# A change to a kernel

A Trainium2 kernel in raw Bass. Each change is traced through the code before it is run; then its result is given, and at the end why.

## The inputs

From the reference program:

~~~python
kernel_name = 'mk_xattn_seq_d4_seqx_r4_45b73f'
~~~

The reference program's inputs, by name, type and shape:

~~~text
x: float32 [8, 512, 256]
ctx_1024: float32 [8, 512, 256]
mask_BxSxS2_bk0: bool [8, 512, 512]
mask_SxS_bk1: bool [512, 512]
L0_xattn_qn_w: float32 [256]
L0_xattn_qn_b: float32 [256]
L0_xattn_cn_w: float32 [256]
L0_xattn_cn_b: float32 [256]
L0_xattn_n2_w: float32 [256]
L0_xattn_n2_b: float32 [256]
L0_xattn_q_w: float32 [256, 256]
L0_xattn_kv_w: float32 [256, 512]
L0_xattn_proj_w: float32 [256, 256]
L0_xattn_proj_b: float32 [256]
L0_xattn_fc1_w: float32 [256, 1024]
L0_xattn_fc1_b: float32 [1024]
L0_xattn_fc2_w: float32 [1024, 256]
L0_xattn_fc2_b: float32 [256]
L1_xattn_ca_qw: float32 [256, 256]
L1_xattn_ca_qb: float32 [256]
L1_xattn_ca_kw: float32 [256, 256]
L1_xattn_ca_kb: float32 [256]
L1_xattn_ca_vw: float32 [256, 256]
L1_xattn_ca_vb: float32 [256]
L1_xattn_ca_ow: float32 [256, 256]
L1_xattn_ca_ob: float32 [256]
L1_xattn_sa_qw: float32 [256, 256]
L1_xattn_sa_qb: float32 [256]
L1_xattn_sa_kw: float32 [256, 256]
L1_xattn_sa_kb: float32 [256]
L1_xattn_sa_vw: float32 [256, 256]
L1_xattn_sa_vb: float32 [256]
L1_xattn_sa_ow: float32 [256, 256]
L1_xattn_sa_ob: float32 [256]
L1_xattn_w1: float32 [256, 1024]
L1_xattn_b1: float32 [1024]
L1_xattn_w2: float32 [1024, 256]
L1_xattn_b2: float32 [256]
L1_xattn_ln1_g: float32 [256]
L1_xattn_ln1_b: float32 [256]
L1_xattn_ln2_g: float32 [256]
L1_xattn_ln2_b: float32 [256]
L1_xattn_ln3_g: float32 [256]
L1_xattn_ln3_b: float32 [256]
L2_xattn_ln1_g: float32 [256]
L2_xattn_ln1_b: float32 [256]
L2_xattn_w_qkv: float32 [768, 256]
L2_xattn_w_prj1: float32 [256, 256]
L2_xattn_b_prj1: float32 [256]
L2_xattn_ln2_g: float32 [256]
L2_xattn_ln2_b: float32 [256]
L2_xattn_w_q: float32 [256, 256]
L2_xattn_w_kv: float32 [512, 256]
L2_xattn_w_prj2: float32 [256, 256]
L2_xattn_b_prj2: float32 [256]
L2_xattn_ln3_g: float32 [256]
L2_xattn_ln3_b: float32 [256]
L2_xattn_w_fc1: float32 [1024, 256]
L2_xattn_b_fc1: float32 [1024]
L2_xattn_w_fc2: float32 [256, 1024]
L2_xattn_b_fc2: float32 [256]
L3_xattn_wq: float32 [256, 1024]
L3_xattn_wk: float32 [256, 1024]
L3_xattn_wv: float32 [256, 1024]
L3_xattn_wo: float32 [1024, 256]
L3_xattn_norm_w: float32 [256]
~~~

## The kernel

This version passes the check below. Parts that the changes do not touch are left out, as marked.

~~~python
from contextlib import ExitStack
import numpy as np
import concourse.bass as bass
from concourse import mybir
P = 128
B = 8
S = 512
D = 256
C = D // P
T = S // P
H = 16
DH = D // H
DL = 64
# ... lines 14 to 16 left out
G = H // 4
STEPS = G * T
SLOTS = 2 * STEPS
NP = H // 2
# ... lines 21 to 29 left out
AX = mybir.AxisListType.X
STAGES = range(5)
OWN_KEYS = (2, 3)
MASKED = (0, 2)
CAUSAL = 3
BIASED = (1, 2)
MLP = (0, 2, 4)
def head(g, j):
# ... lines 38 to 62 stand in the diff
    def __init__(self, s, b, parity):
        self.s, self.b, self.parity = s, b, parity
class Body:
    def __init__(self, prev, cur, nxt, count_masks=False):
        self.prev, self.cur, self.nxt = prev, cur, nxt
# ... lines 68 to 84 stand in the diff
    def maxima(self):
        n, steps = LEADS[self.mlp] if self.cur is not None else 2 * STEPS, []
        for i, counts in enumerate(maxima_plan(self.mlp, self.out)):
            if self.cur is None and i < STEPS // 2:
# ... lines 89 to 91 left out
            for k in counts:
                pairs = range(n, n + k)
                n += k
                step.append([divmod(at, 2 * STEPS) for at in pairs if at < 2 * STEPS or self.nxt is not None])
            steps.append(tuple(step))
            if self.mlp and i == MLP_AFTER:
                n += IN_BLOCK
        return steps
    def at(self, slot):
        return [(who, u) for k, who, u in self.uses if k == slot]
def tail_extras(n, kt):
# ... lines 103 to 108 left out
    if kt == 1 and m == 5 and b + 1 < B:
        names += [f"x{b + 1}_{c}" for c in range(C)]
# ... lines 111 to 114 left out
    if kt >= 2 and m in (1, 2) and b:
        names.append(f"y{b - 1}_{2 * m + kt - 4}")
    if kt >= 2 and 3 <= m < 7 and b + 1 < B:
        names.append(f"v{b + 1}_{2 * m + kt - 8}")
    return names
TAIL_FIRST = [f"x0_{c}" for c in range(C)] + ["q0", "k0", "q1", "k1"] + [f"v0_{i}" for i in range(2 * T)] + ["m0"]
TAIL_END = [f"s{PAIRS - 1}"] + [f"y{B - 1}_{t}" for t in range(T)]
TAIL = TAIL_FIRST + [name for at in range(PAIRS * T) for name in tail_extras(*divmod(at, T))] + TAIL_END
TAIL_AT = {name: i for i, name in enumerate(TAIL)}
assert len(TAIL_AT) == len(TAIL)
class Place:
    def __init__(self, body, before, step=0, i=0):
        self.body, self.before, self.step, self.i = body, before, step, i
    def fills(self, who, use):
# ... lines 129 to 134 stand in the diff
        out.append((0, [(Body(s - 1 if s else None, s, s), B - 1, 0, 1)]))
        out.append((B // 2 - 1, [(Body(s, s, s), o - 1, o, o + 1) for o in (1, 2)]))
        out.append((0, [(Body(s, s, s + 1 if s < 4 else None, count_masks=s == 1), B - 2, B - 1, 0)]))
    out.append((0, [(Body(4, None, None), B - 1, None, None)]))
    return out
def with_leads(parts):
    bodies = [body for _, part in parts for body, *_ in part]
    for body, after in zip(bodies, bodies[1:]):
        body.out = LEADS[after.mlp]
    return parts
SCHEDULE = with_leads(schedule())
FILLS = sum(len(body.uses) * max(turns, 1) for turns, bodies in SCHEDULE for body, *_ in bodies)
# ... lines 147 to 149 left out
for _n in ("gc", "bc"):
    VECS[_n] = C
for _s in BIASED:
# ... lines 153 to 164 left out
N_QKV = 3 * C * D + D
N_WO = C * D + 2 * D
def reads(s):
    return 2 if s in (*MASKED, CAUSAL) else 1
def per_unit(s):
    mlp = 1 if s in MLP else 0
# ... lines 171 to 187 left out
def build(nc, x, ctx, ctxT, maskB, maskBT, maskS, maskST, vecs, wa, wm1, wm2, w5, eye, tri, triT, out):
    with ExitStack() as stack:
        def sb(name, shape, dt=F32):
            return stack.enter_context(nc.sbuf_tensor(name, shape, dt))
        def ps(name, shape):
            return stack.enter_context(nc.psum_tensor(name, shape, F32))
        def semaphore(name):
            return stack.enter_context(nc.semaphore(name))
        sem = {n: semaphore(n) for n in PER[0]}
        small_full = semaphore("small_full")
        small_read = semaphore("small_read")
# ... lines 199 to 202 left out
        qkv_in = semaphore("qkv_in")
# ... lines 204 to 222 left out
        tail_exp_done = semaphore("tail_exp_done")
        tail_pv_done = semaphore("tail_pv_done")
        tail_summed = semaphore("tail_summed")
        tail_o_scaled = semaphore("tail_o_scaled")
# ... lines 227 to 232 stand in the diff
                step = sum(len(body.uses) for body, *_ in bodies)
                def one_turn(i, before):
                    for body, *bs in bodies:
                        units = [None if st is None else Unit(st, 2 * i + o if turns else o, o % 2)
                                 for st, o in zip((body.prev, body.cur, body.nxt), bs)]
                        run(Place(body, before, step if turns else 0, i), *units)
                        before += len(body.uses)
                if turns:
                    with eng.Fori(0, turns) as i:
                        one_turn(i, before)
                else:
                    one_turn(0, before)
                before += step * max(turns, 1)
                yield before
            assert before == FILLS
# ... lines 248 to 255 left out
        xw = sb("xw", [P, T, D])
        xe = sb("xe", [P, T, D])
        xn = sb("xn", [P, T, D])
        hT = sb("hT", [P, C, S])
        cT = sb("cT", [P, C, S])
        gel = sb("gel", [P, FC, S])
        gel_flat = gel[:].rearrange("p m n -> p (m n)")
        stats = sb("stats", [P, 2, T, 6])
        mom = sb("mom", [P, 2, T, 2])
        var = sb("var", [P, 4, T])
        rstd = sb("rstd", [P, 2, T])
        eps = sb("eps", [P, 2, T])
        mhalf = sb("mhalf", [P, T])
        scratch = sb("scratch", [P, 16])
        parts = sb("parts", [P, 8 * S + P], BF16)
        low5 = sb("low5", [P, 2, 8 * S])
        out5 = sb("out5", [P, 2, 8 * S])
        V = sb("V", [P, 2, T, H, 32])
        probs = sb("probs", [P, 2, 4, S])
        oN = sb("oN", [P, 4, S])
        sums = sb("sums", [P, DL])
        rsum = sb("rsum", [P, 2, DL])
        nmb4 = sb("nmb4", [P, 2, T, P], BF16)
        pens = sb("pens_sb", [P, 2, T * S], BF16)
        valid = sb("valid", [P, S])
        valid64 = sb("valid64", [P, DL])
        vtmp = sb("vtmp", [P, S])
        Wqkv = sb("Wqkv", [P, N_QKV])
        Wo = sb("Wo", [P, N_WO])
        W1 = sb("W1", [P, C, FF])
        W2 = sb("W2", [P, FC, D])
        vec = sb("vec", [P, NVEC])
        v_row = Wqkv[:, 3 * C * D:]
        o_row, z_row = Wo[:, C * D:(C + 1) * D], Wo[:, (C + 1) * D:]
        ident = sb("ident", [P, P])
        identb = sb("identb", [P, P], BF16)
        onesb = sb("onesb", [P, P], BF16)
        onesf = sb("onesf", [P, DL])
        trib = sb("trib", [P, 2, P], BF16)
        tri_row = sb("tri_row", [P, S], BF16)
        trif = probs[:, 0, 0, 0:2 * P].rearrange("p (a n) -> p a n", a=2)
        Qf = low5[:, 0].rearrange("p (u a c n) -> p u a c n", u=2, a=2, c=C)
        Kf = low5[:, 1].rearrange("p (u a c n) -> p u a c n", u=2, a=2, c=C)
        Qb = out5[:, 0, 0:4 * S].bitcast(BF16).rearrange("p (u a c n) -> p u a c n", u=2, a=2, c=C)
        Kb = out5[:, 0, 4 * S:6 * S].bitcast(BF16).rearrange("p (u c n) -> p u c n", u=2, c=C)
# ... lines 301 to 304 left out
        cn = gel_flat[:, T * D:2 * T * D].rearrange("p (t d) -> p t d", t=T)
        hM = out5[:, 1, 4 * S:6 * S].rearrange("p (c n) -> p c n", c=C)
        oC, rB = oN[:, 0:C, :], oN[:, C:2 * C, :]
# ... lines 308 to 325 left out
        wq, wk, wv = (Wqkv[:, i * C * D:(i + 1) * C * D].rearrange("p (c n) -> p c n", c=C) for i in range(3))
        wo = Wo[:, 0:C * D].rearrange("p (c n) -> p c n", c=C)
        def v_(name, i=0):
            return vec[:, VCOL[name] + i:VCOL[name] + i + 1]
        def rows_of(j):
            return slice(32 * j, 32 * (j + 1))
        psS_both = ps("psS", [P, 2, S])
# ... lines 333 to 341 left out
        def _(sp):
            def tokens(a):
                return a.rearrange("(t p) d -> p t d", p=P)
            def at_row(a, u):
                a = a[u.b]
                return a if isinstance(u.b, int) else bass.AP(tensor=a.tensor, offset=sp.snap(a.offset), ap=a.ap)
            def store_outputs(u, g):
                sp.wait_ge(sem["o_out"], count("o_out", u, g + 1))
                sp.dma_start(o_mid[u.parity, g], oT[:, g % 2, :]).then_inc(sem[f"o_stored{g % 2}"], 16)
            def gather_outputs(u):
                for k in range(2):
                    sp.wait_ge(sem[f"o_stored{k}"], count(f"o_stored{k}", u, 32))
                strips = o_mid[u.parity].rearrange("g (j r) n -> g j r n", j=4)
                sp.dma_start(sums[:], strips[:, :, DH, :].rearrange("g j (q n) -> g j q n", n=DL)).then_inc(sem["sums_in"], 16)
                for c in range(C):
                    for a in range(2):
                        g = 2 * c + a
                        sp.dma_start(oC[DL * a:DL * (a + 1), c, :], strips[g, :, 0:DH, :]).then_inc(sem["o_in"], 16)
            def spread_recips(u):
                sp.wait_ge(sem["recip"], count("recip", u, PER[u.s]["recip"]))
                sp.dma_start(r_mid[u.parity].rearrange("g j (q n) -> (g j q) n", n=DL), rsum[:, 0, :]).then_inc(sem["recip_out"], 16)
                sp.wait_ge(sem["recip_out"], count("recip_out", u, 16))
                for c in range(C):
                    rows = r_mid[u.parity, 2 * c:2 * c + 2].rearrange("a j n -> (a j) n")
                    rows = bass.AP(tensor=rows.tensor, offset=rows.offset, ap=[list(rows.ap[0]), [0, DH], list(rows.ap[1])])
# ... lines 367 to 373 stand in the diff
                    src = tokens(at_row(x if nxt.s == 0 else x_mid, nxt))
                    if positive(n := count("normed", nxt, 0)):
                        sp.wait_ge(sem["normed"], n)
                    sp.dma_start(xw[:], src).then_inc(sem["x_in"], 16)
                if prev is not None:
                    src = tokens(at_row(x if prev.s == 0 else x_mid, prev))
                    if positive(n := count("x_out", prev, 0)):
                        sp.wait_ge(sem["x_out"], n)
                    sp.dma_start(xe[:], src).then_inc(sem["xe_in"], 16)
                if nxt is not None:
                    if nxt.s == 0:
                        src = tokens(at_row(ctx, nxt))
                        if positive(n := count("pens", nxt, 0)):
                            sp.wait_ge(sem["pens"], n)
                        sp.dma_start(cw, src).then_inc(sem["ctx_in"], 16)
# ... lines 389 to 400 stand in the diff
                    store_outputs(cur, 1)
                if prev is not None:
                    store(place, prev)
                if cur is not None:
                    store_outputs(cur, 2)
            for dst, src in ((vec[:], vecs), (ident[:], eye), (trif[:, 0], tri), (trif[:, 1], triT)):
                sp.dma_start(dst, src).then_inc(consts_in, 16)
            sp.dma_start(Wqkv[:], wa[0, :, 0:N_QKV]).then_inc(qkv_in, 16)
# ... lines 409 to 419 stand in the diff
                        sp.dma_start(Wo[:], wa[s, :, N_QKV:]).then_inc(wo_in, 16)
                    if s in (1, 3):
                        sp.dma_start(W1[:], wm1[(s + 1) // 2]).then_inc(wm_in, 16)
                        sp.dma_start(W2[:], wm2[(s + 1) // 2]).then_inc(wm_in, 16)
                    if s == 1:
                        for i, m in enumerate((maskS, maskST)):
                            sp.dma_start(masks[:, i, :].rearrange("p (t n) -> p t n", t=T),
                                         m.rearrange("(t p) n -> p t n", p=P)).then_inc(maskS_in, 16)
                if n == 6:
# ... lines 429 to 431 left out
                    copies = bass.AP(tensor=valid_mid.tensor, offset=valid_mid.offset, ap=[[0, H], [1, S]])
                    sp.dma_start(valid64[:], copies.rearrange("h (q n) -> h q n", n=DL)).then_inc(valid_in, 16)
            sp.wait_ge(sem["x_out"], AHEAD["x_out"] + 16 * B * 5)
            for b in range(B):
                if b >= 2:
                    sp.wait_ge(out_stored, 16 * (b - 1))
                sp.dma_start(x5[b % 2][:], tokens(x_mid[b])).then_inc(tail_x_in[b % 2], 16)
# ... lines 439 to 441 left out
                sp.dma_start(c5[b % 2], ctxT[b].rearrange("(c p) n -> p c n", p=P)).then_inc(tail_c_in[b % 2], 16)
                if b == 0:
                    for i, dst in enumerate((Wq5[:], Wk5, Wv5, Wo5)):
                        sp.dma_start(dst, w5[i].rearrange("p (c n) -> p c n", c=NP if i == 3 else C)).then_inc(w5_in, 16)
                if b >= 1:
                    name = f"y{b - 1}_{T - 1}"
                    sp.wait_ge(tail_small_read[tail_bank(name)], tail_fills(name) + 2)
                    sp.dma_start(tokens(out[b - 1]), x5[(b - 1) % 2][:]).then_inc(out_stored, 16)
            name = f"y{B - 1}_{T - 1}"
            sp.wait_ge(tail_small_read[tail_bank(name)], tail_fills(name) + 2)
            sp.dma_start(tokens(out[B - 1]), x5[(B - 1) % 2][:]).then_inc(out_stored, 16)
            sp.wait_ge(out_stored, 16 * B)
        @block.tensor
        def _(pe):
            def transposes(dst, c, src):
# ... lines 457 to 465 stand in the diff
                    for c in range(n):
                        last = nc.tensor.matmul(dst[:, i * D:(i + 1) * D], src[:, c, t * P:(t + 1) * P], w[:, c, :],
                                                start=c == 0, stop=c == n - 1)
                return last
            def max_scores(place, u, i, k, ahead):
                g, qt = divmod(i, T)
                c, a, q = g // 2, g % 2, u.parity
# ... lines 473 to 479 stand in the diff
                if positive(r := count("s_read", u, (2 * i + k) * reads(u.s))):
                    pe.wait_ge(sem["s_read"], r)
                for e in range(2):
                    j = 2 * (1 - k) + e
                    last = nc.tensor.matmul(psS[e][:, 0:n], Qb[rows_of(j), q, a, c, qt * P:(qt + 1) * P], Kb[rows_of(j), q, c, 0:n],
                                            start=True, stop=True)
                last.then_inc(sem["s_full"], 1)
            def exp_scores(place, u, i):
                g, kt = divmod(i, T)
                c, a, q = g // 2, g % 2, u.parity
                q0 = kt * P if u.s == CAUSAL else 0
                if kt == 0:
                    pe.wait_ge(small_read, place.fills("cur", f"m{g}") + 2 if g else place.start() + 1)
# ... lines 493 to 497 left out
                for j in range(4):
                    last = nc.tensor.matmul(psT[j][:, q0:S], Kf[rows_of(j), q, a, c, kt * P:(kt + 1) * P], Qf[rows_of(j), q, a, c, q0:S],
# ... lines 500 to 502 left out
                for j in range(4):
                    if u.s in MASKED:
                        last = nc.tensor.matmul(psT[j], identb[:], pens[:, 1, kt * S:(kt + 1) * S], start=False, stop=True)
                    if u.s == CAUSAL:
# ... lines 507 to 515 stand in the diff
                for j in range(4):
                    last = nc.tensor.matmul(psO[32 * j:32 * j + 32, q0:S], V[:, u.parity, kt, head(g, j), :],
                                            probs[:, i % 2, j, q0:S], start=kt == 0, stop=kt == T - 1)
                last.then_inc(sem["pv_done"], 1)
# ... lines 520 to 558 stand in the diff
                last.then_inc(small_full, 1)
            def hidden(place, u, m):
                if m >= 2:
                    pe.wait_ge(sem["f_read"], count("f_read", u, m - 1))
                for c in range(C):
                    if m == 0:
                        pe.wait_ge(small_read, place.fills("prev", f"h{c}") + 2)
                    last = nc.tensor.matmul(psT[m % 2], W1[:, c, m * P:(m + 1) * P], hM[:, c, :], start=c == 0, stop=c == C - 1)
                last.then_inc(sem["f_full"], 1)
            def from_hidden(place, u, t, part):
                if t == 0 and part == 0:
                    pe.wait_ge(sem["f_read"], count("f_read", u, FC))
                dst = psT[2] if t < 2 else small[:]
                for m in range(FC // 2 * part, FC // 2 * (part + 1)):
                    last = nc.tensor.matmul(dst[:, (t % 2) * D:(t % 2 + 1) * D], gel[:, m, t * P:(t + 1) * P], W2[:, m, :],
                                            start=m == 0, stop=m == FC - 1)
                if t == 1 and part:
                    last.then_inc(sem["z_full"], 1)
                if t == 3 and part:
                    last.then_inc(small_full, 1)
            def mlp(place, u, cur, nxt):
                def maximum_next(n):
                    if nxt is not None:
                        max_scores(place, nxt, n // 2, n % 2, True)
                if cur is not None:
                    pe.wait_ge(sem["exp_done"], count("exp_done", cur, 2 * (MLP_AFTER + 1)))
                for m in range(FC):
# ... lines 586 to 592 stand in the diff
                        maximum_next(FC + 2 * t + part)
            def body(place, prev, cur, nxt):
                units = (cur, nxt)
                def maxima(pairs):
                    for ahead, n in pairs:
# ... lines 598 to 604 stand in the diff
                        if after_mlp:
                            pe.wait_ge(sem["z_read"], count("z_read", prev, 1))
                        exp_scores(place, cur, i)
                    for owner, use in place.body.at(2 * i):
                        fill(place, owner, use, prev, cur, nxt)
# ... lines 610 to 618 stand in the diff
                        fill(place, owner, use, prev, cur, nxt)
                    maxima(after)
                    if place.body.mlp and i == MLP_AFTER:
                        mlp(place, prev, cur, nxt)
# ... lines 623 to 625 left out
            for n, _ in enumerate(walk(pe, body)):
# ... lines 627 to 631 left out
            def tail_fill(name):
                bank = tail_bank(name)
                dst = tail_small[bank]
                kind = name[0]
                i, part = (int(k) for k in (name[1:] + "_0").split("_")[:2])
# ... lines 637 to 670 left out
            def tail_max_scores(at):
                n, qt = divmod(at, T)
# ... lines 673 to 707 left out
            pe.wait_ge(small_read, FILLS + 1)
# ... lines 709 to 734 left out
        def _(act):
            def exponentials(u, i, pair):
                q0 = (i % T) * P if u.s == CAUSAL else 0
# ... lines 738 to 740 left out
                two = slice(2 * pair, 2 * pair + 2)
                nc.scalar.activation(probs[:, i % 2, two, q0:S], psT_all[:, two, q0:S], ACT.Exp, scale=float(DH) ** -0.5)\
                    .then_inc(sem["exp_done"], 1)
            def take_outputs(u, g):
                act.wait_ge(sem["pv_done"], count("pv_done", u, T * (g + 1)))
                if positive(k := count(f"o_stored{g % 2}", u, 16 * (g // 2))):
                    act.wait_ge(sem[f"o_stored{g % 2}"], k)
# ... lines 748 to 775 stand in the diff
            def gelus(u):
                for m in range(FC):
                    act.wait_ge(sem["f_full"], count("f_full", u, m + 1))
                    nc.scalar.activation(gel[:, m, :], psT[m % 2], ACT.Gelu, bias=v_(f"f{u.s}", m)).then_inc(sem["f_read"], 1)
            def body(place, prev, cur, nxt):
                for slot in range(SLOTS):
                    i, half = divmod(slot, 2)
                    if half == 0 and cur is not None:
                        exponentials(cur, i, 0)
                        exponentials(cur, i, 1)
                    for who, use in place.body.at(slot):
                        take(place, who, use, prev, cur, nxt)
                    if slot == 0 and prev is not None:
                        take_outputs(prev, G - 1)
                    if half == 0 and i % T == 0 and i and cur is not None:
                        take_outputs(cur, i // T - 1)
                    if nxt is not None and nxt.s == 0 and slot == MASKS_AT[place.body.mlp]:
                        act.wait_ge(sem["mask_in"], count("mask_in", nxt, 32))
                        if cur is not None:
                            act.wait_ge(sem["s_read"], count("s_read", cur, 2 * STEPS * reads(cur.s)))
# ... lines 796 to 809 left out
            def tail_take(name):
                kind = name[0]
                i, part = (int(k) for k in (name[1:] + "_0").split("_")[:2])
# ... lines 813 to 844 left out
        def _(dve):
# ... lines 846 to 863 left out
            def normalise(k, src, dst, tiles=range(T), centre=True):
                for t in tiles:
                    r = rstd[:, k, t:t + 1]
                    if centre:
                        last = nc.vector.tensor_scalar(dst[:, t, :], src[:, t, :], mom[:, k, t, 0:1], r, ALU.subtract, ALU.mult)
                    else:
                        last = nc.vector.tensor_scalar(dst[:, t, :], src[:, t, :], r, None, ALU.mult)
                return last
            def maximum(u, i, k):
                g, qt = divmod(i, T)
                n = (qt + 1) * P if u.s == CAUSAL else S
                row = MAX_ROW[g % 2] + DL * (1 - k)
                dve.wait_ge(sem["s_full"], count("s_full", u, 2 * i + k + 1))
                if reads(u.s) == 2:
                    penalty = tri_row[:, S - n:S] if u.s == CAUSAL else pens[:, 0, qt * S:(qt + 1) * S]
                    if u.s == 0 and i == 0 and k == 0:
                        dve.wait_ge(sem["pens"], count("pens", u, 1))
                    if positive(r := count("s_read", u, 2 * (2 * i + k))):
                        dve.wait_ge(sem["s_read"], r)
                    nc.vector.memset(scratch[:, 6:7], 0.0)
                    for e in range(2):
                        at = row + 32 * e
                        nc.vector.tensor_tensor_reduce(junk[:, e, 0:n], psS[e][:, 0:n], penalty, 1.0, -3.0e38,
                                                       ALU.add, ALU.max, nmb4[:, g % 2, qt, at:at + 1]).then_inc(sem["s_read"], 1)
                else:
                    nc.vector.tensor_reduce(nmb4[:, g % 2, qt, row:row + 33:32], psS_both[:, :, 0:n], AX, ALU.max)\
# ... lines 890 to 920 stand in the diff
                if kind == "w":
                    dve.wait_ge(small_read, place.fills(who, use) + 2)
                    nc.vector.tensor_scalar(vtmp[:], valid[:], 1.0, None, ALU.min).then_inc(valid_set, 1)
# ... lines 924 to 926 left out
                    nc.vector.tensor_tensor(valid[:], valid[:], vtmp[:], ALU.mult).then_inc(valid_set, 1)
            def reciprocals(u):
# ... lines 929 to 934 left out
                nc.vector.tensor_tensor(rsum[:, 0, :], rsum[:, 1, :], valid64[:], ALU.mult).then_inc(sem["recip"], 1)
            def take_hidden(place, u, k):
# ... lines 937 to 940 left out
                else:
                    dve.wait_ge(small_full, place.fills("prev", "z") + 1)
                xs = xe[:, 2 * k:2 * k + 2, :]
                nc.vector.tensor_tensor(xs, xs, src.rearrange("p (t n) -> p t n", t=2), ALU.add)\
                    .then_inc(small_read if k else sem["z_read"], 1)
            def between(place, slot, prev, nxt):
                mlp = place.body.mlp
                if nxt is not None:
                    if slot in X_STATS:
                        if slot == X_STATS[0]:
                            dve.wait_ge(sem["x_in"], count("x_in", nxt, 16))
                        before_attention(nxt, xw, 1, X_STATS.index(slot))
                    if slot == X_NORMALISE[0]:
                        dve.wait_ge(sem["rstd"], count("rstd", nxt, 1))
                        normalise(0, xw, xn, halves(0))
                    if slot == X_NORMALISE[1]:
                        normalise(0, xw, xn, halves(1)).then_inc(sem["normed"], 1)
                if nxt is not None and nxt.s == 0:
                    if slot in C_STATS[mlp]:
                        if slot == C_STATS[mlp][0]:
                            dve.wait_ge(sem["ctx_in"], count("ctx_in", nxt, 16))
                        before_attention(nxt, cw, 2, C_STATS[mlp].index(slot))
                    if slot == C_NORMALISE[mlp][0]:
                        dve.wait_ge(sem["rstd"], count("rstd", nxt, 2))
                        normalise(0, cw, cn, halves(0))
                    if slot == C_NORMALISE[mlp][1]:
                        normalise(0, cw, cn, halves(1)).then_inc(sem["normed"], 1)
                if prev is not None and slot == RECIP_AT:
# ... lines 969 to 975 stand in the diff
                        dve.wait_ge(sem["stats_m"], count("stats_m", prev, 1))
                        nc.vector.memset(scratch[:, 3:4], 0.0)
                        aggregate(1).then_inc(sem["moments_m"], 1)
                    if slot == MLP_NORMALISE[0]:
                        dve.wait_ge(sem["rstd_m"], count("rstd_m", prev, 1))
                        normalise(1, xe, xn, halves(0))
                    if slot == MLP_NORMALISE[1]:
                        normalise(1, xe, xn, halves(1)).then_inc(sem["normed_m"], 1)
            def mlp(place, u, nxt):
                for n in range(IN_BLOCK):
                    if nxt is not None:
                        maximum(nxt, n // 2, n % 2)
                    if n == 3 * IN_BLOCK // 4:
                        take_hidden(place, u, 0)
                take_hidden(place, u, 1)
            def body(place, prev, cur, nxt):
# ... lines 992 to 1011 left out
            nc.vector.memset(nmb4[:], 0.0).then_inc(consts_set, 1)
            nc.vector.memset(scratch[:, 2:3], 0.0).then_inc(sem["x_out"], AHEAD["x_out"])
            nc.vector.memset(scratch[:, 0:1], 0.0).then_inc(small_read, 1)
# ... lines 1015 to 1023 left out
            def tail_take(name):
                kind = name[0]
                i, part = (int(k) for k in (name[1:] + "_0").split("_")[:2])
# ... lines 1027 to 1031 left out
                if kind == "v":
                    nc.vector.tensor_copy(V5[i % 2][:, part // 2, S:2 * S], src[:]).then_inc(tail_small_read[bank], 1)
                elif kind == "y":
                    xs = x5[i % 2][:, part, :]
                    nc.vector.tensor_tensor(xs, xs, src[:, 0:D], ALU.add).then_inc(tail_small_read[bank], 1)
                else:
# ... lines 1038 to 1043 left out
                    nc.vector.tensor_tensor(o5[b % 2][:, m, :], psO5[i % 2], vtmp[:], ALU.mult).then_inc(tail_o_scaled, 1)
            def tail_maximum(at):
                n, qt = divmod(at, T)
                dve.wait_ge(tail_s_full, at + 1)
                nc.vector.tensor_reduce(nmb[n % 2][:, qt, 0:P:DL], psS_both[:], AX, ALU.max, negate=True).then_inc(tail_s_read, 1)
# ... lines 1049 to 1054 left out
            def tail_normalise(b):
                dve.wait_ge(tail_rstd, b + 1)
                normalise(0, x5[b % 2], xn, centre=False).then_inc(tail_normed, 1)
# ... lines 1058 to 1083 left out
        def _(pool):
            def rsqrt(u, n):
                pool.wait_ge(sem["moments"], count("moments", u, n))
                nc.gpsimd.tensor_tensor(var[:, 0, :], mom[:, 0, :, 1], eps[:, 0, :], ALU.add).then_inc(sem["variance"], 1)
                pool.wait_ge(sem["variance"], count("variance", u, n))
                nc.gpsimd.tensor_tensor(rstd[:, 0, :], var[:, 0, :], mhalf[:], ALU.pow).then_inc(sem["rstd"], 1)
            def rsqrt_mlp(u):
                pool.wait_ge(sem["moments_m"], count("moments_m", u, 1))
                nc.gpsimd.tensor_tensor(var[:, 3, :], mom[:, 1, :, 1], eps[:, 0, :], ALU.add).then_inc(sem["variance_m"], 1)
                pool.wait_ge(sem["variance_m"], count("variance_m", u, 1))
                nc.gpsimd.tensor_tensor(rstd[:, 1, :], var[:, 3, :], mhalf[:], ALU.pow).then_inc(sem["rstd_m"], 1)
            def bias_x(r):
                for t in range(T):
# ... lines 1097 to 1103 stand in the diff
                pool.wait_ge(sem["o_in"], count("o_in", u, 64))
                pool.wait_ge(sem["recip_in"], count("recip_in", u, 32))
                nc.gpsimd.tensor_tensor(oC, oC, rB, ALU.mult).then_inc(sem["o_scaled"], 1)
            def body(place, prev, cur, nxt):
                if nxt is not None:
                    rsqrt(nxt, 1)
                if prev is not None:
# ... lines 1111 to 1113 left out
                if prev is not None:
                    scale(prev)
                if nxt is not None and nxt.s == 0:
                    rsqrt(nxt, 2)
                if nxt is not None:
                    q_low(place, nxt, 0)
                if prev is not None and prev.s in MLP:
# ... lines 1121 to 1125 left out
            def tail_rsqrt(b):
                pool.wait_ge(tail_moments, b + 1)
                nc.gpsimd.tensor_tensor(var[:, 1, :], mom[:, 0, :, 0], mom[:, 0, :, 0], ALU.mult).then_inc(tail_variance, 1)
                pool.wait_ge(tail_variance, 3 * b + 1)
                nc.gpsimd.tensor_tensor(var[:, 2, :], mom[:, 0, :, 1], var[:, 1, :], ALU.add).then_inc(tail_variance, 1)
                pool.wait_ge(tail_variance, 3 * b + 2)
                nc.gpsimd.tensor_tensor(var[:, 0, :], var[:, 2, :], eps[:, 1, :], ALU.add).then_inc(tail_variance, 1)
                pool.wait_ge(tail_variance, 3 * b + 3)
                nc.gpsimd.tensor_tensor(rstd[:, 0, :], var[:, 0, :], mhalf[:], ALU.pow).then_inc(tail_rstd, 1)
            def tail_sum(n, kt):
# ... lines 1136 to 1142 left out
                nc.gpsimd.tensor_tensor(pacc[n % 2], before, P5[kt], ALU.add).then_inc(tail_summed, 1)
# ... lines 1144 to 1169 left out
def kernel(**inputs):
# ... lines 1171 to 1186 left out
    wa = np.stack([np.concatenate([in_chunks(q), in_chunks(k), in_chunks(v), np.broadcast_to(bv, (P, D)),
# ... lines 1188 to 1225 left out
~~~

## The check

Each version is built for the chip and then run in the instruction-level simulator with its race detector on. The run must end, and the outputs must be finite and agree with the reference within bounds. A version can fail by a data race, a semaphore race, a deadlock, NaN or inf, wrong values, a read of memory that it has not written, or a refusal by the build. The simulator fills memory that was never written with NaN and refuses most reads of bytes that still belong to an earlier tile.

## Change 1, to the kernel above

~~~diff
--- before.py
+++ after.py
@@ -38,25 +38,32 @@
     return 8 * (g // 2) + 2 * j + g % 2
 MAX_ROW = (DH, 0)
 MLP_AFTER = 9
-CUR_USES = {True: {"m1": 1, "m2": 11, "m3": 17}, False: {"m1": 1, "m2": 10, "m3": 21}}
-Y_USES = {True: {"y0": 10, "y1": 12}, False: {"y0": 17, "y1": 19}}
-MLP_USES = {"h0": 18, "h1": 19, "z": 19.5}
-CTX_USES = {True: {"c0": 13, "c1": 14}, False: {"c0": 12, "c1": 12}}
-NXT_USES = {True: {"x0": 7, "x1": 8, "q0": 9, "k0": 16, "q1": 21, "m0": 22, "k1": 23, "v0": 25, "v1": 27},
-            False: {"x0": 7, "x1": 9, "q0": 11, "k0": 13, "q1": 23, "m0": 25, "k1": 27, "v0": 29, "v1": 31}}
-COUNT_USES = {"w": 30}
+HALF = S // 2
+def uses_at(text):
+    return [(int(names[0]), use) for names in (part.split() for part in text.split(",")) for use in names[1:]]
+def columns_of(use):
+    return slice(HALF * int(use[2]), HALF * (int(use[2]) + 1)) if use[2:] else slice(0, S)
+def tiles_of(use):
+    return [int(t) for t in use[1:]]
+CUR_USES = {True: uses_at("0 m1, 1 v2, 3 v3, 4 m2, 20 m3"), False: uses_at("0 m1, 1 v2, 3 v3, 12 m2, 20 m3")}
+Y_USES = {True: uses_at("10 y01, 12 y23"), False: uses_at("14 y0, 15 y1, 17 y2, 19 y3")}
+MLP_USES = uses_at("18 h0, 19 h1")
+CTX_USES = {True: uses_at("13 c0, 14 c1"), False: uses_at("10 c0 c1")}
+NXT_USES = {True: uses_at("6 x0, 7 x1, 9 q0, 16 k0, 21 q1, 23 k1, 24 m0, 27 v0, 29 v1"),
+            False: uses_at("6 x0, 7 x1, 9 q00, 10 q01, 11 k00, 13 k01, 21 q10, 23 q11, 25 k10, 26 m0, 27 k11, 29 v0, 31 v1")}
+COUNT_USES = uses_at("30 w")
 MASKS_AT = {True: 17, False: 15}
 LEADS = {True: 24, False: 16}
 IN_BLOCK = 16
 def maxima_plan(mlp, out):
     if mlp:
-        last = (1, 1, 0) if out > IN_BLOCK else (0, 0, 0)
-        return [(0, 0, 0)] + 8 * [(1, 0, 0)] + 3 * [(0, 0, 0)] + 4 * [last]
+        last = [(0, 1, 1)] + 3 * [(1, 1, 0)] if out > IN_BLOCK else 4 * [(0, 0, 0)]
+        return [(0, 0, 0)] + 8 * [(1, 0, 0)] + 3 * [(0, 0, 0)] + last
     if out > LEADS[False]:
         return 8 * [(1, 1, 0)] + 4 * [(1, 1, 1)] + 2 * [(1, 1, 0)] + 2 * [(1, 2, 1)]
     return 16 * [(1, 1, 0)]
-X_STATS, X_NORMALISE = (2, 3), (5, 6)
-C_STATS, C_NORMALISE = {True: (8, 9), False: (7, 8)}, {True: (11, 12), False: (10, 11)}
+X_STATS, X_NORMALISE = (2, 3), (5, 5)
+C_STATS, C_NORMALISE = {True: (8, 9), False: (6, 7)}, {True: (11, 12), False: (9, 10)}
 MLP_STATS, MLP_NORMALISE = (13, 14), (16, 17)
 RECIP_AT = 5
 class Unit:
@@ -68,17 +75,17 @@
         self.mlp = prev in MLP
         found = []
         if cur is not None:
-            found += [(k, "cur", u) for u, k in CUR_USES[self.mlp].items()]
+            found += [(k, "cur", u) for k, u in CUR_USES[self.mlp]]
         if prev is not None:
-            found += [(k, "prev", u) for u, k in Y_USES[self.mlp].items()]
+            found += [(k, "prev", u) for k, u in Y_USES[self.mlp]]
             if self.mlp:
-                found += [(k, "prev", u) for u, k in MLP_USES.items()]
+                found += [(k, "prev", u) for k, u in MLP_USES] + [(2 * MLP_AFTER + 1.5, "prev", "z")]
         if nxt == 0:
-            found += [(k, "nxt", u) for u, k in CTX_USES[self.mlp].items()]
+            found += [(k, "nxt", u) for k, u in CTX_USES[self.mlp]]
         if nxt is not None:
-            found += [(k, "nxt", u) for u, k in NXT_USES[self.mlp].items()]
+            found += [(k, "nxt", u) for k, u in NXT_USES[self.mlp]]
         if count_masks:
-            found += [(k, "nxt", u) for u, k in COUNT_USES.items()]
+            found += [(k, "nxt", u) for k, u in COUNT_USES]
         self.out = LEADS[False]
         self.uses = sorted(found, key=lambda f: f[0])
         self.order = {(who, u): i for i, (_, who, u) in enumerate(self.uses)}
@@ -129,6 +136,12 @@
         return self.i * self.step + (self.before + self.body.order[who, use])
     def start(self):
         return self.i * self.step + self.before
+    def named(self, who, begins):
+        return [use for _, owner, use in self.body.uses if owner == who and use.startswith(begins)]
+    def first(self, who, begins):
+        return self.named(who, begins)[0]
+    def last(self, who, begins):
+        return self.named(who, begins)[-1]
 def schedule():
     out = [(0, [(Body(None, None, 0), None, None, 0)])]
     for s in range(5):
@@ -227,6 +240,8 @@
         out_stored = semaphore("out_stored")
         def count(name, u, k):
             return u.b * PER[u.s][name] + (AHEAD.get(name, 0) + B * sum(PER[i][name] for i in range(u.s)) + k)
+        def wait_taken(eng, place, who, use):
+            eng.wait_ge(small_read, place.fills(who, use) + 2)
         def walk(eng, run):
             before = 0
             for turns, bodies in SCHEDULE:
@@ -367,7 +382,7 @@
                     sp.dma_start(rB[:, c, :], rows).then_inc(sem["recip_in"], 16)
             def store(place, u):
                 dst = tokens(at_row(x_mid, u))
-                sp.wait_ge(small_read, place.fills("prev", "z" if u.s in MLP else "y1") + 2)
+                wait_taken(sp, place, "prev", "z" if u.s in MLP else place.last("prev", "y"))
                 sp.dma_start(dst, xe[:]).then_inc(sem["x_out"], 16)
             def body(place, prev, cur, nxt):
                 if nxt is not None:
@@ -389,12 +404,20 @@
                         for i, m in enumerate((maskB, maskBT)):
                             sp.dma_start(masks[:, i, :].rearrange("p (t n) -> p t n", t=T),
                                          at_row(m, nxt).rearrange("(t p) n -> p t n", p=P)).then_inc(sem["mask_in"], 16)
-                    elif nxt.s not in OWN_KEYS:
-                        sp.wait_ge(small_read, place.start() + 1)
-                        sp.dma_start(cT[:], at_row(ctxT, nxt).rearrange("(c p) n -> p c n", p=P)).then_inc(sem["ctx_in"], 16)
+                new_keys = nxt is not None and nxt.s and nxt.s not in OWN_KEYS
+                new_stage = cur is not None and nxt is not None and nxt.s != cur.s
+                if new_keys:
+                    keys = at_row(ctxT, nxt).rearrange("(c p) n -> p c n", p=P)
                 if prev is not None:
                     store_outputs(prev, G - 1)
                     gather_outputs(prev)
+                if cur is not None and (new_keys or new_stage):
+                    wait_taken(sp, place, "cur", "v3")
+                if new_stage:
+                    sp.dma_start(Wqkv[:], wa[nxt.s, :, 0:N_QKV]).then_inc(qkv_in, 16)
+                if new_keys:
+                    sp.dma_start(cT[:], keys).then_inc(sem["ctx_in"], 16)
+                if prev is not None:
                     spread_recips(prev)
                 if cur is not None:
                     store_outputs(cur, 0)
@@ -409,11 +432,8 @@
             sp.dma_start(Wo[:], wa[0, :, N_QKV:]).then_inc(wo_in, 16)
             sp.dma_start(W1[:], wm1[0]).then_inc(wm_in, 16)
             sp.dma_start(W2[:], wm2[0]).then_inc(wm_in, 16)
-            for n, fills in enumerate(walk(sp, body)):
+            for n, _ in enumerate(walk(sp, body)):
                 s, kind = divmod(n - 1, 3)
-                if n >= 1 and s < 4 and kind == 1:
-                    sp.wait_ge(small_read, fills + 1)
-                    sp.dma_start(Wqkv[:], wa[s + 1, :, 0:N_QKV]).then_inc(qkv_in, 16)
                 if n >= 1 and s < 5 and kind == 0:
                     if s:
                         sp.wait_ge(sem["x_out"], AHEAD["x_out"] + 16 * B * s)
@@ -457,9 +477,9 @@
                 for t in range(T):
                     last = nc.tensor.transpose(dst[:, t * P:(t + 1) * P], src[:, t, c * P:(c + 1) * P], ident[:])
                 return last
-            def projection(dst, w, cols, src):
+            def projection(dst, w, cols, src, tokens=slice(0, S)):
                 for c in range(C):
-                    last = nc.tensor.matmul(dst[:], w[:, c, cols], src[:, c, :], start=c == 0, stop=c == C - 1)
+                    last = nc.tensor.matmul(dst[:, tokens], w[:, c, cols], src[:, c, tokens], start=c == 0, stop=c == C - 1)
                 return last
             def token_major(dst, tiles, src, n, w):
                 for i, t in enumerate(tiles):
@@ -473,7 +493,7 @@
                 n = (qt + 1) * P if u.s == CAUSAL else S
                 if qt == 0 and k == 0 and a == 0:
                     if ahead:
-                        pe.wait_ge(small_read, place.fills("nxt", f"k{c}") + 2)
+                        wait_taken(pe, place, "nxt", place.last("nxt", f"k{c}"))
                     else:
                         pe.wait_ge(small_read, place.start() + 1)
                     pe.wait_ge(sem["q_low"], count("q_low", u, c + 1))
@@ -507,9 +527,11 @@
                         last = nc.tensor.matmul(psT[j][:, q0:q0 + P], identb[:], trib[:, 1, :], start=False, stop=True)
                     if not plain and j % 2:
                         last.then_inc(sem["st_full"], 1)
-            def outputs(u, i):
+            def outputs(place, u, i):
                 g, kt = divmod(i, T)
                 q0 = kt * P if u.s == CAUSAL else 0
+                if i in (2, 3):
+                    wait_taken(pe, place, "cur", f"v{i}")
                 pe.wait_ge(sem["exp_done"], count("exp_done", u, 2 * i + 2))
                 if kt == 0 and positive(k := count("o_out", u, g)):
                     pe.wait_ge(sem["o_out"], k)
@@ -520,39 +542,39 @@
             def fill(place, who, use, prev, cur, nxt):
                 u = {"prev": prev, "cur": cur, "nxt": nxt}[who]
                 dst = small
-                kind, part = use[0], use[1:]
+                kind = use[0]
                 if kind == "x":
                     pe.wait_ge(sem["normed"], count("normed", u, 1))
                 if kind == "c":
                     pe.wait_ge(sem["normed"], count("normed", u, 2))
                 if use == "h0":
                     pe.wait_ge(sem["normed_m"], count("normed_m", u, 1))
-                if use == "k0" and u.s not in OWN_KEYS and u.s:
+                if kind == "k" and use == place.first(who, "k0") and u.s not in OWN_KEYS and u.s:
                     pe.wait_ge(sem["ctx_in"], count("ctx_in", u, 16))
                 if kind == "m":
-                    pe.wait_ge(sem["s_read"], count("s_read", u, 2 * T * (int(part) + 1) * reads(u.s)))
-                if use == "q0":
+                    pe.wait_ge(sem["s_read"], count("s_read", u, 2 * T * (int(use[1]) + 1) * reads(u.s)))
+                if kind == "q" and use == place.first(who, "q0"):
                     pe.wait_ge(qkv_in, 16 * (u.s + 1))
-                if use == "y0":
+                if kind == "y" and use == place.first(who, "y"):
                     pe.wait_ge(wo_in, 16 * (u.s + 1))
                     pe.wait_ge(sem["o_scaled"], count("o_scaled", u, 1))
                 pe.wait_ge(small_read, place.fills(who, use) + 1)
                 if kind in "xch":
-                    last = transposes(dst, int(part), cn if kind == "c" else xn)
+                    last = transposes(dst, int(use[1]), cn if kind == "c" else xn)
                 elif kind in "qkv":
                     keys = hT if u.s in OWN_KEYS else cT
-                    i = int(part)
+                    i = int(use[1])
                     if kind == "v":
-                        last = token_major(dst, (2 * i, 2 * i + 1), keys, C, wv)
+                        last = token_major(dst, tiles_of(use), keys, C, wv)
                     else:
-                        last = projection(dst, wq if kind == "q" else wk, slice(i * P, (i + 1) * P), hT if kind == "q" else keys)
+                        last = projection(dst, wq if kind == "q" else wk, slice(i * P, (i + 1) * P), hT if kind == "q" else keys,
+                                          columns_of(use))
                 elif kind == "m":
                     for qt in range(T):
-                        last = nc.tensor.matmul(dst[:, qt * P:(qt + 1) * P], nmb4[:, int(part) % 2, qt, :], identb[:],
+                        last = nc.tensor.matmul(dst[:, qt * P:(qt + 1) * P], nmb4[:, int(use[1]) % 2, qt, :], identb[:],
                                                 start=True, stop=True)
                 elif kind == "y":
-                    i = int(part)
-                    last = token_major(dst, (2 * i, 2 * i + 1), oC, C, wo)
+                    last = token_major(dst, tiles_of(use), oC, C, wo)
                 else:
                     for kt in range(T):
                         last = nc.tensor.matmul(dst[:], onesb[:], pens[:, 1, kt * S:(kt + 1) * S], start=kt == 0, stop=kt == T - 1)
@@ -586,7 +608,7 @@
                     hidden(place, u, m)
                     maximum_next(m)
                 if cur is not None:
-                    outputs(cur, MLP_AFTER)
+                    outputs(place, cur, MLP_AFTER)
                 for t in range(T):
                     for part in range(2):
                         from_hidden(place, u, t, part)
@@ -598,7 +620,7 @@
                         max_scores(place, units[ahead], n // 2, n % 2, ahead)
                 for i, (before, beside, after) in enumerate(place.body.maxima()):
                     late = place.body.at(2 * i + 1)
-                    long = any(use[0] in "qkvyw" for _, use in late)
+                    long = any(use in ("q0", "q1", "k0", "k1", "w") for _, use in late)
                     after_mlp = place.body.mlp and i == MLP_AFTER + 1
                     maxima(before)
                     if cur is not None:
@@ -610,9 +632,9 @@
                     if not long:
                         maxima(beside)
                     if i == 0 and prev is not None:
-                        outputs(prev, STEPS - 1)
+                        outputs(place, prev, STEPS - 1)
                     if i > 0 and cur is not None and not after_mlp:
-                        outputs(cur, i - 1)
+                        outputs(place, cur, i - 1)
                     if long:
                         maxima(beside)
                     for owner, use in late:
@@ -748,28 +770,27 @@
                 nc.scalar.activation(oT[:, g % 2, :], psO[:], ACT.Copy).then_inc(sem["o_out"], 1)
             def take(place, who, use, prev, cur, nxt):
                 u = {"prev": prev, "cur": cur, "nxt": nxt}[who]
-                kind, part = use[0], use[1:]
-                if kind not in "xchqk":
+                kind = use[0]
+                if kind not in "xcqk":
                     return
                 src = small
                 act.wait_ge(small_full, place.fills(who, use) + 1)
-                if kind in "xch":
-                    c = int(part)
-                    gain, bias = {"x": (f"g{u.s}", f"b{u.s}"), "c": ("gc", "bc"), "h": (f"gm{u.s}", f"bm{u.s}")}[kind]
-                    last = nc.scalar.activation({"x": hT, "c": cT, "h": hM}[kind][:, c, :], src[:], ACT.Identity, bias=v_(bias, c),
+                c, tokens = int(use[1]), columns_of(use)
+                if kind in "xc":
+                    gain, bias = {"x": (f"g{u.s}", f"b{u.s}"), "c": ("gc", "bc")}[kind]
+                    last = nc.scalar.activation({"x": hT, "c": cT}[kind][:, c, :], src[:], ACT.Identity, bias=v_(bias, c),
                                                 scale=v_(gain, c))
                 elif kind in "qk":
-                    c = int(part)
                     for a in range(2):
                         if u.s in BIASED:
                             bias = v_(f"{kind}{a}_{u.s}", c)
                         else:
                             bias = 0.0 if kind == "q" else v_(f"k{a}")
-                        last = nc.scalar.activation((Qf if kind == "q" else Kf)[:, u.parity, a, c, :], src[:], ACT.Identity,
+                        last = nc.scalar.activation((Qf if kind == "q" else Kf)[:, u.parity, a, c, tokens], src[:, tokens], ACT.Identity,
                                                     bias=bias, scale=v_(f"mine{a}"))
                     if kind == "k":
                         bias = v_(f"kb{u.s}", c) if u.s in BIASED else 0.0
-                        last = nc.scalar.activation(Kb[:, u.parity, c, :], src[:], ACT.Identity, bias=bias)
+                        last = nc.scalar.activation(Kb[:, u.parity, c, tokens], src[:, tokens], ACT.Identity, bias=bias)
                 last.then_inc(small_read, 1)
             def penalties(i):
                 return nc.scalar.activation(pens[:, i, :], masks[:, i, :], ACT.Copy, scale=-BIG)
@@ -890,31 +911,33 @@
                         .then_inc(sem["s_read"], 1)
             def take(place, who, use, prev, cur, nxt):
                 u = {"prev": prev, "cur": cur, "nxt": nxt}[who]
-                kind, part = use[0], use[1:]
-                if kind not in "vmyw":
+                kind = use[0]
+                if kind not in "vmywh":
                     return
                 src = small
                 dve.wait_ge(small_full, place.fills(who, use) + 1)
                 if kind == "v":
-                    i = int(part)
-                    dst = V[:, u.parity, 2 * i:2 * i + 2, :, 0:DH]
-                    values = src[:].rearrange("p (t h d) -> p t h d", t=2, h=H)
-                    if u.s in BIASED:
-                        bias = v_row.rearrange("p (h d) -> p h d", h=H)
-                        for t in range(2):
-                            last = nc.vector.tensor_tensor(dst[:, t], values[:, t], bias, ALU.add)
-                    else:
-                        last = nc.vector.tensor_copy(dst, values)
+                    for i, t in enumerate(tiles_of(use)):
+                        dst = V[:, u.parity, t, :, 0:DH]
+                        values = src[:, i * D:(i + 1) * D].rearrange("p (h d) -> p h d", h=H)
+                        if u.s in BIASED:
+                            last = nc.vector.tensor_tensor(dst, values, v_row.rearrange("p (h d) -> p h d", h=H), ALU.add)
+                        else:
+                            last = nc.vector.tensor_copy(dst, values)
+                elif kind == "h":
+                    c = int(use[1])
+                    last = nc.vector.tensor_scalar(hM[:, c, :], src[:], v_(f"gm{u.s}", c), v_(f"bm{u.s}", c), ALU.mult, ALU.add)
                 elif kind == "m":
-                    g = int(part)
+                    g = int(use[1])
                     with_max = Qf[:, u.parity, g % 2, g // 2, :]
                     last = nc.vector.tensor_tensor(with_max, with_max, src[:], ALU.subtract)
                 elif kind == "y":
-                    i = int(part)
-                    if use == "y0":
+                    tiles = tiles_of(use)
+                    if use == place.first(who, "y"):
                         dve.wait_ge(sem["biased"], count("biased", u, 1))
-                    xs = xe[:, 2 * i:2 * i + 2, :]
-                    last = nc.vector.tensor_tensor(xs, xs, src[:].rearrange("p (t n) -> p t n", t=2), ALU.add)
+                    xs = xe[:, tiles[0]:tiles[-1] + 1, :]
+                    values = src[:, 0:len(tiles) * D].rearrange("p (t n) -> p t n", n=D)
+                    last = nc.vector.tensor_tensor(xs, xs, values, ALU.add)
                 else:
                     last = nc.vector.tensor_scalar(valid[:], src[:], 1.0 / BIG, float(S), ALU.mult, ALU.add)
                 last.then_inc(small_read, 1)
@@ -969,7 +992,7 @@
                     reciprocals(prev)
                 if mlp:
                     if slot == MLP_STATS[0]:
-                        dve.wait_ge(small_read, place.fills("prev", "y1") + 2)
+                        wait_taken(dve, place, "prev", place.last("prev", "y"))
                         token_moments(1, xe, halves(0))
                     if slot == MLP_STATS[1]:
                         token_moments(1, xe, halves(1)).then_inc(sem["stats_m"], 1)
@@ -1097,7 +1120,7 @@
                     last = nc.gpsimd.tensor_tensor(xe[:, t, :], xe[:, t, :], r, ALU.add)
                 return last
             def q_low(place, u, c):
-                pool.wait_ge(small_read, place.fills("nxt", f"q{c}") + 2)
+                wait_taken(pool, place, "nxt", place.last("nxt", f"q{c}"))
                 nc.gpsimd.tensor_tensor(var[:, 1 + c, :], mhalf[:], mhalf[:], ALU.mult)
                 nc.gpsimd.tensor_copy(Qb[:, u.parity, :, c, :], Qf[:, u.parity, :, c, :]).then_inc(sem["q_low"], 1)
             def scale(u):
~~~

### Trace

1. The hunks, in order.
 - Use tables: string form. `v2`, `v3` become `cur` fills in slots 1 and 3. Without an MLP, `q` and `k` split into halves and `y` into four tiles. `m3` moves 17→20 with an MLP; `maxima_plan` and the stats/normalise slots shift.
 - `Body`, `Place`, `wait_taken`: lookups over the fill order.
 - SP: `store` waits the last `y`; the `Wqkv` and `cT` loads move behind `cur`'s `v3`.
 - PE: `projection` takes columns, `outputs` waits for `v2`/`v3`, `fill` takes new names, `long` is narrower.
 - ACT: drops `h`, takes half columns. DVE: takes `h`, one `v` tile, 1–2 `y` tiles. Pool: `q_low` waits the last `q` part.

2. Names. `columns_of("q01")` gives 256:512; `columns_of("x0")` has an empty tail and gives 0:512. `tiles_of("y23")` gives [2,3], `tiles_of("v2")` gives [2]. `first("nxt","k0")` is `k00` or `k0`; `last("nxt","q0")` is `q01` or `q0`. Each (owner, use) pair is unique per body. `z` stays at 2·9+1.5 = 19.5, so `at()` never returns it and `mlp` handles it. The names agree.

3. Is V complete before PV? `v0`, `v1` of `nxt` come at 27/29 or 29/31. The next body's first fill, `m1` in slot 0, waits `place.fills(who, use) + 1`, so `v1` has been taken. `v2` is filled late in i=0 and `v3` late in i=1. `outputs(cur, 2)` runs in i=3 and waits `wait_taken(pe, place, "cur", f"v{i}")`; tile 3 does likewise. Later groups follow these. `outputs(prev, 15)` skips the wait, those tiles being long written. Overwriting the same parity in slot 29 follows `outputs(prev, 15)` of i=0 in PE order, and the DVE waits `small_full`. Closed.

4. Can deferred `v2`/`v3` see new keys or weights? With own keys they read `hT`; the earliest overwrite is `x0` in slot 6, taken after a later `small_full`. The Trainium skill states that matmuls complete in program order. Stage 0 rewrites `cT` in slot 10, or in slots 13 and 14. For DMA loads, SP waits `wait_taken(sp, place, "cur", "v3")`, which covers the weight read and the DVE's read of `v_row`. The stage change happens once in each last body, s=0..3, so `qkv_in` reaches 16·5; `q0` of stage s waits 16(s+1). The removed `fills + 1` wait is replaced by this stronger one.

5. Can SP's new wait block its own cause? SP waits `v3` between `gather_outputs(prev)` and `spread_recips(prev)`. Gathering needs ACT slot 0 and PE's `outputs(prev, 15)`; `v3` is DVE slot 3; `recip` is DVE slot 5. None needs SP's later work. `y0` now at 14 waits `o_scaled`, which needs that chain only. No cycle.

6. Half fills. `q00` writes columns 0:256 of `small`, ACT copies those, and `q01` waits that read. `start=c == 0` clears the bank's bits, but the first half is already consumed. `Kb`, `Kf`, `Qf` receive both halves; `max_scores` waits `last("nxt", "k0")` and `q_low`. For `k1`, pair 16 of the next unit falls after slot 27 when `out` is 24 (12 by i=11, 16 by i=13, next in i=14). Closed.

7. `h` on the DVE: `tensor_scalar` with two fp32 `[P,1]` scalars, PSUM in, SBUF fp32 out, is legal. `vec` was loaded under `consts_in`; the PE needs `ident` under that same semaphore before any `small_full`, though its wait line is left out. `hidden` waits `h{c}` + 2.

8. Slot timing: `c0` is filled in slot 10 and `C_NORMALISE[False][1]` is also 10. Could the DVE wait for the beside maximum first? PE in i=5 issues before, `exp_scores`, fills, beside. The DVE body's order is left out, so the printed lines do not decide it. This case occurs only in the first two bodies, since later `prev` 0 means MLP; with `cur` None no maxima stand that early, leaving one body. `x0` in 6 follows normalise in 5.

9. Lead counts. Without MLP, `m2` in slot 12 needs 24 pairs: 16+12+1 = 29. `m3` in slot 20: nxt pairs issued are 3+3+1 = 7 < 8, so `nmb4[:, 1]` still holds group 3. With MLP, lead 24, `m2` in slot 4 is met, and 32 by i=8. `last` starts `(0,1,1)`, so group 2 of `nxt` follows `m0` in slot 24, and `k1` in 23 precedes it.

10. With MLP, `m3` in slot 20 is i=10, but the MLP block after i=9 issues `nxt` pairs 0..15. Pairs 8..15 are group 1 and write `nmb4[:, 1]`, same columns as group 3. Is that a race? `m3` follows `z` in fill order and waits `z` taken; `take_hidden(place, u, 1)` increments after all 16 maxima. So the accesses are ordered, but `m3` reads the next unit's maxima.

11. What does that do? `with_max` subtracts a per-query, per-head constant, added alike to every key's score; V's sum column divides by the same factor. Softmax cancels any finite shift, so only overflow or total underflow could show. `probs` is fp32 and scores are scaled by 0.25, so a shift of a few units is harmless. Trouble needs a row fully masked in one unit and not in the next (a shift of BIG); `maskS` is common to all batches, while `maskB` is per batch and its density is not printed. The next unit's `m1` still finds its own maxima.

12. Weighing: the riskiest new access is `m3`'s read of `nmb4[:, 1]`; it is ordered by `z`'s `small_read` and its wrong value cancels in the softmax. The moved `Wqkv` load is closed by the `v3` wait. The remaining risks are overflow from masked rows and the unseen DVE order in slot 10. The forecast is a pass, with some doubt left.

Verdict before the run: it passes the check (chance of passing: 67 in 100).

### Result

The version produced NaN or inf.

~~~text
NonfiniteError: rsum has 15 nonfinite elements, 0.18310546875%
~~~

## Trying a fix

Step 10 found the fault, and step 11 wrongly excused it. The 15 nonfinite elements in `rsum` are likely reciprocals of sums that the foreign maximum underflowed. `20 m3` must precede the MLP block of i=9; slot 17, after pair 31 in i=8, serves.

~~~diff
--- before.py
+++ after.py
@@ -46,5 +46,5 @@
 def tiles_of(use):
     return [int(t) for t in use[1:]]
-CUR_USES = {True: uses_at("0 m1, 1 v2, 3 v3, 4 m2, 20 m3"), False: uses_at("0 m1, 1 v2, 3 v3, 12 m2, 20 m3")}
+CUR_USES = {True: uses_at("0 m1, 1 v2, 3 v3, 4 m2, 17 m3"), False: uses_at("0 m1, 1 v2, 3 v3, 12 m2, 20 m3")}
 Y_USES = {True: uses_at("10 y01, 12 y23"), False: uses_at("14 y0, 15 y1, 17 y2, 19 y3")}
 MLP_USES = uses_at("18 h0, 19 h1")
~~~

With lead 24 and one pair in each of i=1..8, all 32 pairs precede the late fill of slot 17, while the MLP block overwrites `nmb4[:, 1]` only after i=9. The slot was free and held `m3` before the change, so `small` keeps one consistent order. The non-MLP plan issues at most the next unit's group 0 before its `m3`. What remains is a second fault in the left-out DVE order or in the other moved fills. Chance of passing: 85 in 100.

The patched version passed the check.

The run confirms that `m3` in slot 17 removes the fault, and so cures it; the patched version was not run on a chip. That underflow made the sums vanish stays an inference: no sum was shown, and lines 929 to 934 of `reciprocals` are left out. The patch gives up only the MLP body's move of `m3` to slot 20; the move from 21 to 20 without an MLP stays.

## Why change 1 failed

The rule comes from the code: `nmb4` has two slots, indexed `g % 2`, so a use of group 3 has to come before group 1 of the next unit is written. Before the change, `m3` in slot 17 stood ahead of the MLP block, in PE order. A chip would be harmed: the order is fixed by semaphores, so it would read the same wrong maxima. Not run.

The trace in hindsight. Step 11 went wrong. Step 10 had the overwrite exactly, "`m3` reads the next unit's maxima", but step 11 held that "Softmax cancels any finite shift" and let the shift pass as one of a few units. A shift that small is indeed harmless, but nothing checked the size. The cancellation is exact only in real arithmetic; the maximum exists to keep fp32 `Exp` in range, with `scale=float(DH) ** -0.5`, that is 0.25. A row whose own scores lie some hundreds below the other unit's maximum loses its whole sum. Its claim that trouble "needs a row fully masked in one unit and not in the next" was too narrow, since any gap of that size suffices.

The printed code showed that two units can differ widely: `maskB` is read per unit through `at_row(m, nxt)`, and at a stage change `nxt` has other weights and can have another mask. That `maskS` is common to all batches, which step 11 counted as a comfort, therefore does not cover the last unit of stage 2, whose `m3` would read maxima of stage 3. `valid`, a count of unmasked keys per query that the `w` fill makes ahead of stage 2, with its `min` against 1, suggests that wholly masked queries are provided for there.

Step 12 then called this read the riskiest new access, yet held that its wrong value cancels, and forecast a pass. The counts in step 9 (29 pairs, and 7 below 8) stand, and the order claimed in step 10 holds. Neither cleared the values.

To carry over. When a use moves past a block that fills a ring buffer for the next unit, check that its slot still holds its own unit's data. Do not excuse a wrong softmax maximum as cancelling unless the shift is bounded within the range of fp32 `Exp`.
